# A change to a kernel

A Trainium2 kernel in raw Bass. Each change is traced through the code before it is run; then its result is given, and at the end why.

## The inputs

From the reference program:

~~~python
kernel_name = 'mk_gnn_resnorm_d4_gnn_r16_1fafc5'
~~~

The reference program's inputs, by name, type and shape:

~~~text
x: float32 [3125, 96]
src: int32 [53125]
dst: int32 [53125]
edge_attr_32: float32 [53125, 32]
L1_gnn_W1_msg: float32 [96, 96]
L1_gnn_W1_edge: float32 [32, 96]
L1_gnn_W1_root: float32 [96, 96]
L1_gnn_b1: float32 [96]
L1_gnn_W2_msg: float32 [96, 96]
L1_gnn_W2_edge: float32 [32, 96]
L1_gnn_W2_root: float32 [96, 96]
L1_gnn_b2: float32 [96]
L3_gnn_W1: float32 [96, 96]
L3_gnn_b1: float32 [96]
L3_gnn_gn_weight: float32 [96]
L3_gnn_gn_bias: float32 [96]
L3_gnn_gn_mean_scale: float32 [96]
L3_gnn_W2: float32 [96, 96]
L3_gnn_b2: float32 [96]
~~~

## The kernel

This version passes the check below. Parts that the changes do not touch are left out, as marked.

~~~python
import concourse.bass as bass
from concourse import mybir
from contextlib import ExitStack, contextmanager
F32 = mybir.dt.float32
F16 = mybir.dt.float16
BF16 = mybir.dt.bfloat16
I32 = mybir.dt.int32
ALU = mybir.AluOpType
ACT = mybir.ActivationFunctionType
X_AXIS = mybir.AxisListType.X
N, F, E = 3125, 96, 53125
P = 125
T = N // P
C = E // P
SRC_MID = N // 2
# ... lines 16 to 19 left out
K = 128
W = 25
S = P // W
NW = N // W
WK = -(-E // (NW * K))
WIN = WK * K
HOTW = T * W + 1
ATW = N + 3
BLK = 4
BANK = 512
G = 5
GE = G * P
HB = 5
EPS = 1e-5
ET = 128
NE_T = 416
EP = NE_T * ET
CH = 104
GT = 4
# ... lines 39 to 51 stand in the diff
    def __call__(self, ins):
        self.n += 1
        ins.then_inc(self.sem, 1)
        self.eng.wait_ge(self.sem, self.n)
@contextmanager
def phase_semaphores(nc):
    made = []
    def sem(name):
        made.append(nc.alloc_semaphore(name=name))
        return made[-1]
    yield sem
    nc.clear_and_free_semaphores(made)
    nc.all_engine_barrier()
def build(nc, x, src, dst, src_cols, ea_t, w, out):
    top = ExitStack()
    with top:
        def keep(name, shape, dt):
            return top.enter_context(nc.sbuf_tensor(name, shape, dt))
        def sem(name):
            return top.enter_context(nc.semaphore(name))
        at = keep("counts", [P, T, ATW], F16)
# ... lines 73 to 83 left out
        y_d = nc.dram_tensor("messages", (N, 2 * F), F16).ap()
        root_d = nc.dram_tensor("root_parked", (P, T, F), F32).ap()
        scan_d = nc.dram_tensor("running_max", (EP, F), F32).ap()
        ctx = dict(nc=nc, sem=sem, at=at, ident=ident, ident16=ident16, dinv=dinv, dinv_lo=dinv_lo, dsqrt=dsqrt,
                   has_in=has_in, end_idx=end_idx, start_f=start_f, ev_d=ev_d, mask_d=mask_d, src_d=src_d, y_d=y_d,
                   root_d=root_d, scan_d=scan_d, w=w, src_cols=src_cols)
# ... lines 90 to 102 stand in the diff
            edge_conv(ctx, "c1", "W1_edge", y1)
        with ExitStack() as st:
            y2 = st.enter_context(nc.sbuf_tensor("y2", [P, T, 2 * F], F16))
            with ExitStack() as s2:
                c1 = s2.enter_context(nc.sbuf_tensor("c1", [P, T, F], F32))
# ... lines 108 to 113 left out
        with ExitStack() as st:
            hs = hop_state(ctx, st, "l2")
# ... lines 116 to 125 left out
def build_counts(c, src, dst, xs, x):
    nc = c["nc"]
    with ExitStack() as st:
        def sb(name, shape, dt):
            return st.enter_context(nc.sbuf_tensor(name, shape, dt))
        tab = dict(iota=sb("iota", [K, HOTW], F16), wbase=sb("wbase", [K, NW], F32), start_i=sb("start_i", [1, NW], I32),
                   start=sb("start", [1, NW + 1], F32), further=sb("further", [1, 3], I32))
# ... lines 133 to 136 left out
def edge_values(c, st, src, dst, tab, xs, x):
    nc, sem, ident = c["nc"], c["sem"], c["ident"]
    def sb(name, shape, dt):
        return st.enter_context(nc.sbuf_tensor(name, shape, dt))
# ... lines 141 to 156 left out
    before = sb("before", [P, S, NW], F32)
# ... lines 158 to 160 left out
    ps = st.enter_context(nc.psum_tensor("hist_ps", [128, BANK], F32))
    ps2 = st.enter_context(nc.psum_tensor("start_ps", [128, BANK], F32))
    ps3 = st.enter_context(nc.psum_tensor("index_ps", [128, BANK], F32))
    s_dst, s_src, s_prev, s_iota, s_ch = (sem(f"k_{n}") for n in ("dst", "src", "prev", "iota", "chain"))
    s_zero, s_by_f, s_turned = (sem(f"k_{n}") for n in ("zero", "by_f", "turned"))
    s_x, s_cols, s_ev, s_mask, s_hot, s_hist, s_part, s_start, s_store = (
        sem(f"k_{n}") for n in ("x", "cols", "ev", "mask", "hot", "hist", "part", "start", "store"))
    dst_v, src_v = (a.rearrange("(p c) -> p c", p=P) for a in (dst, src))
    ev_flat = c["ev_d"].rearrange("e a -> (e a)")
    with nc.Block() as block:
# ... lines 171 to 258 left out
            v.tensor_copy(tab["further"][:, :], count[:, 0:3])
# ... lines 260 to 268 left out
            v.tensor_copy(c["idx_all"][:, :], ps3[:, 0:NE_T])
        @block.tensor
        def _(pe):
            pe.wait_ge(s_hot, 1)
            for g in range(C // G):
                last = pe.matmul(ps[0:P, 0:G * S], hot_t[:, g * G:(g + 1) * G, :].rearrange("p c t -> p (c t)"),
                                 hot_s[:, g * G:(g + 1) * G, :].rearrange("p c s -> p (c s)"),
                                 start=(g == 0), stop=(g == C // G - 1))
            last.then_inc(s_hist, 1)
            pe.wait_ge(s_part, 1)
            for b in range(S):
                last = pe.matmul(ps2[0:1, 0:NW], hist[:, b:b + 1], before[:, b, :], start=(b == 0), stop=(b == S - 1))
            last.then_inc(s_start, 1)
            pe.wait_ge(s_by_f, 1)
            for i in range(GT):
                last = pe.transpose(ps3[0:ET, i * CH:(i + 1) * CH], by_tile_f[:, i, :], ident[0:CH, 0:CH])
            last.then_inc(s_turned, 1)
def table_rounds(c, st, sem, tab):
    nc, at, iota, wbase, start_i = c["nc"], c["at"], tab["iota"], tab["wbase"], tab["start_i"]
    def sb(name, shape, dt):
        return st.enter_context(nc.sbuf_tensor(name, shape, dt))
    hot = sb("hot", [K, S, WK, HOTW], F16)
# ... lines 291 to 294 left out
    ones = sb("deg_ones", [P, 2], F16)
    ps = st.enter_context(nc.psum_tensor("count_ps", [128, 3, 2, BANK], F32))
    ps_deg = st.enter_context(nc.psum_tensor("deg_ps", [128, BANK], F32))
# ... lines 298 to 308 stand in the diff
    POOL_WINDOW = 2
    STEPS = 5
    def pieces(w_slot):
        for b, (lo, hi) in enumerate(((0, FIRST // W), (FIRST // W, T))):
            yield slice(lo, hi), ps[0:P, w_slot, b, 0:(hi - lo) * W].rearrange("p (h d) -> p h d", d=W)
    def products(pe, w_slot, lows, hots):
        for k in range(WK):
            for b, (lo, hi) in enumerate(((0, FIRST), (FIRST, T * W))):
                last = pe.matmul(ps[:, w_slot, b, 0:hi - lo], lows[:, k, :], hots[:, k, lo:hi],
# ... lines 318 to 328 left out
    with nc.Block() as block:
        def load(eng, q, n):
            first = eng.value_load(start_i[0:1, bass.ds(n, 1)], min_val=0, max_val=E)
            eng.dma_start(win[:, bass.ds(n, 1), :, :].rearrange("p o k a -> p (o k a)"),
                          edges_from(first)).then_inc(s_win[q], 16)
        def load_next(eng, q, t):
            eng.wait_ge(s_win[q], 16 * t)
            eng.sem_inc(s_gate, 1)
            load(eng, q, t * S + q)
        @block.sync
        def _(sp):
# ... lines 340 to 361 stand in the diff
        def _(pool):
# ... lines 363 to 382 stand in the diff
        def _(v):
            v.memset(at[:, :, N:ATW], 0.0)
            def steps_of(t):
                edges = [win[:, bass.ds(t * S, S), :, a] for a in range(3)]
                return key_steps(v, edges, bc(wbase[:, bass.ds(t * S, S)], WK), key_n[:, :, :], out_by[:, :, :], far[:, :, :])
            def step(now):
                for make in now:
                    last = make()
                last.then_inc(s_step, 1)
            def tile(t, more):
                v.wait_ge(s_step, STEPS * t + STEPS)
                v.wait_ge(s_low, S * t + 1)
                v.wait_ge(s_hot, S * t + 1)
                v.tensor_copy(lkey[:, :, :], out_by[:, :, :])
                v.tensor_copy(key[:, :, :], key_n[:, :, :]).then_inc(s_key, 1)
                v.wait_ge(s_key, t + 1)
                nxt = steps_of(t + 1) if more else None
                for q in range(S):
                    v.wait_ge(s_bank, S * t + q + 1)
                    for k in range(WK):
                        last = v.tensor_scalar(hot[:, q, k, :], iota[:, :], key[:, q, k:k + 1], None, ALU.is_equal)
                    v.wait_ge(s_low, S * t + q + 2)
                    v.tensor_scalar(low[:, q, :, :], low[:, q, :, :], 0.0, None, ALU.is_equal).then_inc(s_hot, 1)
                    if more:
                        if q == 0:
                            for r in range(S):
                                v.wait_ge(s_win[r], 16 * t + 32)
                        v.wait_ge(s_step, STEPS * (t + 1) + q)
                        step(next(nxt))
            v.sem_inc(s_low, 1)
            v.sem_inc(s_hot, 1)
# ... lines 414 to 423 left out
        def _(pe):
            with pe.Fori(0, T) as t:
                for q in range(S):
                    n = t * S + q
                    pe.wait_ge(s_flush, n + (S + 1 - ago[q]))
                    pe.wait_ge(s_hot, n + 2)
# ... lines 430 to 451 stand in the diff
    def rounds_and_windows(eng, on_round, on_window):
        n_round = eng.value_load(further[0:1, 0:1], min_val=1, max_val=E // WIN)
        n_window = eng.value_load(further[0:1, 1:2], min_val=1, max_val=NW)
        with eng.Fori(0, n_round) as r:
# ... lines 456 to 458 left out
    with nc.Block() as block:
        @block.sync
        def _(sp):
            def on_round(r):
                sp.wait_ge(s_round, 2 * r + 2)
                sp.sem_inc(s_gate, 1)
            def on_window(n, m):
                sp.wait_ge(s_added, m + 1)
                sp.sem_inc(s_gate, 1)
# ... lines 468 to 522 left out
def degrees(c):
    nc, sem, at, ident = c["nc"], c["sem"], c["at"], c["ident"]
    with ExitStack() as st:
        def sb(name, shape, dt):
            return st.enter_context(nc.sbuf_tensor(name, shape, dt))
# ... lines 528 to 531 left out
        ps2 = st.enter_context(nc.psum_tensor("end_ps", [128, BANK], F32))
# ... lines 533 to 538 left out
        with nc.Block() as block:
# ... lines 540 to 556 left out
            def _(v):
# ... lines 558 to 562 left out
                v.tensor_scalar(loops[:, :], deg[:, :], 1.0, None, ALU.add).then_inc(s_sq, 1)
# ... lines 564 to 573 left out
                v.scalar_tensor_tensor(c["dsqrt"][:, :], loops[:, :], 1.0 / LO, c["dinv"][:, :], ALU.mult, ALU.mult)
                v.wait_ge(s_end, 1)
                ch(v.tensor_scalar(e[:, :], ps2[0:P, 0:T], 1.0, 0.0, ALU.subtract, ALU.max))
# ... lines 577 to 591 stand in the diff
        nc = c["nc"]
        self.sq = sq
        self.mean, self.var, self.y, self.e = (
            st.enter_context(nc.sbuf_tensor(f"{tag}_{k}", [P, n], F32)) for k in ("mean", "var", "y", "e"))
        self.s_mid, self.s_sq, self.s_var, self.s_root = (c["sem"](f"{tag}_{k}") for k in ("mid", "sq", "var", "root"))
        self.groups = 0
    def vector(self, v, ch, g, h):
# ... lines 599 to 604 left out
        v.tensor_tensor(x, x, bc(mean, F), ALU.subtract).then_inc(self.s_mid, 1)
        v.wait_ge(self.s_sq, g + 1)
        ch(v.reduce_sum(var, sq, X_AXIS))
        v.tensor_scalar(var, var, 1.0 / F, EPS, ALU.mult, ALU.add).then_inc(self.s_var, 1)
# ... lines 609 to 612 left out
    def scalar(self, act, g):
        act.wait_ge(self.s_mid, g + 1)
        act.activation(self.sq, self.xs[:, g * self.n:(g + 1) * self.n, :], ACT.Square).then_inc(self.s_sq, 1)
        act.wait_ge(self.s_var, g + 1)
        act.activation(self.y[:, :], self.var[:, :], ACT.Sqrt).then_inc(self.s_root, 1)
def newton(v, ch, y, e, d):
    ch(v.tensor_tensor(e, y, y, ALU.mult))
# ... lines 620 to 628 stand in the diff
        s_ch, s_pre, s_prehi, s_cl, s_b = (sem(f"{tag}_{n}") for n in ("ch", "pre", "prehi", "cl", "b"))
        s_pe, s_clo, s_w, s_uf, s_hi, s_u = (sem(f"{tag}_{n}") for n in ("pe", "clo", "w", "uf", "hi", "u"))
        s_out, s_stored = sem(f"{tag}_out"), sem(f"{tag}_stored")
        rn = RowNorm(c, st, f"{tag}_n", norm, u[tail % 2][:, 0:G, :].bitcast(F32)) if norm is not None else None
        b_sb = st.enter_context(nc.sbuf_tensor(f"{tag}_bias", [P, F], F32)) if bias else None
        def program(eng, one):
            if pairs:
                with eng.Fori(0, pairs) as i:
                    for hop in range(2):
                        for t in range(T):
                            one(hop, t, i * (2 * T) + (hop * T + t + 1), False)
            for hop in range(tail):
                for t in range(T):
                    one(hop, t, (2 * pairs + hop) * T + t + 1, hop == tail - 1)
        with nc.Block() as block:
# ... lines 644 to 651 stand in the diff
                    for g in range(NG):
                        sp.wait_ge(s_out, g + 1)
                        sp.dma_start(node_view(out)[:, g * G:(g + 1) * G, :], norm[:, g * G:(g + 1) * G, :]).then_inc(s_stored, 16)
                    sp.wait_ge(s_stored, 16 * NG)
            @block.tensor
            def _(pe):
                def one(hop, t, n, last_hop):
                    pe.wait_ge(s_w, n)
                    for k in range(T):
                        if t == 0:
                            pe.wait_ge(s_u, n + k)
                        last = pe.matmul(ps[:, t % HB, 0:2 * F], at[:, k, t * P:t * P + 128], u[hop][:, k, :],
                                         start=(k == 0), stop=(k == T - 1))
                    last.then_inc(s_pe, 1)
                program(pe, one)
            @block.scalar
            def _(act):
                for g in range(NG):
# ... lines 670 to 676 stand in the diff
                    act.wait_ge(s_pe, n)
# ... lines 678 to 687 stand in the diff
                ch = Chain(v, s_ch)
                dinv = c["dinv"]
                for g in range(NG + 1):
                    if g < NG:
                        gs = slice(g * G, (g + 1) * G)
                        v.tensor_tensor(uf[:, gs, :], x0[:, gs, :], bc(c["dinv_lo"][:, gs], F), ALU.mult).then_inc(s_pre, 1)
                    if g:
                        gs = slice((g - 1) * G, g * G)
                        v.wait_ge(s_prehi, g)
                        v.scalar_tensor_tensor(u[0][:, gs, F:2 * F], u[0][:, gs, 0:F], -LO, uf[:, gs, :],
                                               ALU.mult, ALU.add).then_inc(s_u, G)
# ... lines 699 to 705 stand in the diff
                    gs = slice(g * G, (g + 1) * G)
                    ch(v.tensor_tensor(uf[:, gs, :], uf[:, gs, :], bc(c["dsqrt"][:, gs], F), ALU.mult))
                    if bias:
                        ch(v.tensor_tensor(uf[:, gs, :], uf[:, gs, :], b_sb[:, :].unsqueeze(1).to_broadcast([P, G, F]), ALU.add))
                    if rn:
                        rn.vector(v, ch, g, uf[:, gs, :]).then_inc(s_out, 1)
                def one(hop, t, n, last_hop):
                    b = t % HB
                    v.wait_ge(s_clo, n)
# ... lines 715 to 727 stand in the diff
    nc, sem, ident = c["nc"], c["sem"], c["ident"]
    m = 2 * F if w2 else F
# ... lines 730 to 733 left out
    with ExitStack() as st:
        def sb(name, shape, dt=F32):
            return st.enter_context(nc.sbuf_tensor(f"{tag}_{name}", shape, dt))
# ... lines 737 to 744 left out
        pt = st.enter_context(nc.psum_tensor(f"{tag}_pt", [128, 3, BANK], F32))
        py = st.enter_context(nc.psum_tensor(f"{tag}_py", [128, 4, BANK], F32))
        s_w, s_scaled, s_t, s_c, s_y, s_hi, s_o, s_st, s_ch, s_n, s_m = (
            sem(f"{tag}_{n}") for n in ("w", "scaled", "t", "c", "y", "hi", "o", "st", "ch", "n", "m"))
# ... lines 749 to 755 left out
        with nc.Block() as block:
# ... lines 757 to 807 left out
                def copy(i):
                    r = turns[i]
                    act.wait_ge(s_t, i + 1)
                    a = dict(accum_out=part[:, i:i + 1]) if graph_norm else {}
                    act.activation(xt[0:F, r.start * P:r.stop * P], pt[0:F, i % 3, 0:len(r) * P], ACT.Copy, **a).then_inc(s_c, 1)
# ... lines 813 to 840 left out
            def _(v):
# ... lines 842 to 847 left out
                if graph_norm:
# ... lines 849 to 856 left out
                    v.sem_inc(s_m, 1)
# ... lines 858 to 861 left out
                    v.scalar_tensor_tensor(col[:, 5:6], col[:, 0:1], col[:, 4:5], par[:, 1:2], ALU.mult, ALU.add).then_inc(s_m, 1)
                group = 0
                for b, r in enumerate(batches):
# ... lines 865 to 867 left out
                    if w2:
                        v.wait_ge(s_hi, b + 1)
# ... lines 870 to 874 left out
def edge_conv(c, tag, w_edge, y):
    nc, ident, ident16, ea_d = c["nc"], c["ident"], c["ident16"], c["ea_d"]
    idx_all = c["idx_all"]
# ... lines 878 to 894 stand in the diff
        back = sb("back", [ET, 2, GT * F], F32)
        wf = back[:, 0, 0:F]
        we = sb("we", [AE, F], F16)
        srcs = sb("srcs", [P, TE], F16)
        off = sb("offset_srcs", [P, TE], F16)
        hot = sb("hot", [P, RING, TE], F16)
# ... lines 901 to 903 left out
        tr = st.enter_context(nc.psum_tensor(f"{tag}_tr", [128, 2, BANK], F32))
        s_w, s_wf, s_we, s_init, s_zero, s_idx, s_msg, s_scan, s_tr, s_back, s_gate, s_srcs, s_off, s_hot, s_took, s_evac = (
            sem(f"{tag}_{n}") for n in ("w", "wf", "we", "init", "zero", "idx", "msg", "scan", "tr", "back", "gate", "srcs",
                                        "off", "hot", "took", "evac"))
# ... lines 908 to 913 stand in the diff
                def load_srcs(i, width):
                    sp.wait_ge(s_off, i + 1)
                    sp.sem_inc(s_gate, 1)
                    sp.dma_start(srcs[:, 0:width], c["src_d"][:, bass.ds(i * (IT * ET) + FROM_POOL * ET, width)]
                                 .to_broadcast([P, width])).then_inc(s_srcs, 16)
                def load_group(i, g, width):
                    n = i * GT + g
# ... lines 921 to 937 stand in the diff
            def _(pool):
                for s in (s_msg, s_scan, s_tr, s_back):
                    pool.sem_inc(s, GT)
                pool.sem_inc(s_off, 1)
                for s in s_st:
# ... lines 943 to 984 stand in the diff
                    n = i * GT + g
                    pe.wait_ge(s_back, n + (GT - 1))
                    pe.wait_ge(s_scan, n + (GT + 1))
                    for j in range(GT):
                        last = pe.transpose(tr[0:ET, g % 2, j * F:(j + 1) * F], scanned[0:F, g % 2, j * ET:(j + 1) * ET], ident[0:F, 0:F])
# ... lines 990 to 1010 stand in the diff
            @block.vector
            def _(v):
                def one_hots(i, h, took=None):
# ... lines 1014 to 1021 stand in the diff
                    k = g % 2
                    v.wait_ge(s_mk[k], 32 * i + 16 * (g // 2) + 16)
                    v.wait_ge(s_tr, n + (GT - 1))
                    v.wait_ge(s_scan, n + GT)
# ... lines 1026 to 1066 stand in the diff
                    act.wait_ge(s_srcs, 16 * i + 16)
                    act.activation(off[:, :], srcs[:, :], ACT.Identity, bias=lane[:, 0:1]).then_inc(s_off, 1)
                def evacuate(i):
                    act.wait_ge(s_took, i * NC + NC)
                    act.wait_ge(s_msg, i * GT + GT)
                    for b in range(NB):
                        n = min(2, TAKEN - 2 * b)
                        last = act.activation(gat[:, FROM_POOL + 2 * b:FROM_POOL + 2 * b + n, :],
                                              acc[:, b, 0:n * 2 * F].rearrange("p (j f) -> p j f", f=2 * F), ACT.Copy)
                    last.then_inc(s_evac, 1)
                def send_back(i, g):
                    n = i * GT + g
                    act.wait_ge(s_st[g % 2], 32 * i + 16 * (g // 2) + 16)
                    act.wait_ge(s_tr, n + (GT + 1))
                    act.activation(back[:, g % 2, :], tr[0:ET, g % 2, 0:GT * F], ACT.Copy, scale=1.0 / YS).then_inc(s_back, 1)
# ... lines 1082 to 1101 stand in the diff
    def __init__(self, c, st, tag, res):
        self.c, self.res = c, res
        self.root = st.enter_context(c["nc"].sbuf_tensor(f"{tag}_root", [P, T, F], F32))
        self.s_maxima = [c["sem"](f"{tag}_maxima{g}") for g in range(T // G)]
        self.s_root, self.s_ready = c["sem"](f"{tag}_root"), c["sem"](f"{tag}_ready")
    def gpsimd(self, pool):
        for t in range(T):
            pool.indirect_dma_start(out=self.res[:, t, :], out_offset=None, in_=self.c["scan_d"],
                                    in_offset=bass.IndirectOffsetOnAxis(ap=self.c["end_idx"][:, t:t + 1], axis=0),
                                    ).then_inc(self.s_maxima[t // G], 16)
    def sync(self, sp):
        sp.dma_start(self.root[:, :, :], self.c["root_d"]).then_inc(self.s_root, 16)
    def vector(self, v, ch, g):
# ... lines 1115 to 1120 left out
        v.sem_inc(self.s_ready, 1)
def conv_result(c, tag, res, norm):
    nc, sem = c["nc"], c["sem"]
# ... lines 1124 to 1170 left out
~~~

## The check

Each version is built for the chip and then run in the instruction-level simulator with its race detector on. The run must end, and the outputs must be finite and agree with the reference within bounds. A version can fail by a data race, a semaphore race, a deadlock, NaN or inf, wrong values, a read of memory that it has not written, or a refusal by the build. The simulator fills memory that was never written with NaN and refuses most reads of bytes that still belong to an earlier tile. The race detector takes semaphore waits and drains, with what follows from them, as order. Queue order serves between TensorE's matmuls and transposes, except in the row-tile case below; on another engine it does not order a compute instruction's write after an earlier compute instruction's read, whatever the distance. It also counts as data races, when nothing orders them, two engines on one PSUM bank and 32-partition quadrant, reads included; two matmuls from different row tiles of one tiling mode into one bank and quadrant; and two Pool instructions in which different Q7 cores both read or both write the same 16 partitions, the cores being counted from each operand's start partition. A wait on an engine's compute instruction covers its earlier compute instructions. Most reads of SBUF or PSUM bytes last written under another tensor's name are refused, padding included.

## Change 1, to the kernel above

~~~diff
--- before.py
+++ after.py
@@ -39,13 +39,13 @@
 GW = GT * ET
 IT = 16
 N_IT = NE_T // IT
-FROM_POOL = 12
-CHUNK = 5
-RING = 13
+FROM_POOL = 11
+CHUNKS = (range(0, 5), range(5, 9), range(9, 13), range(13, 17), range(17, 21), range(21, 25))
+NC = len(CHUNKS)
+RING = 2 * max(len(r) for r in CHUNKS)
 AE = 4 * 32
-PREP = 800
-NPREP = 32 * E // (P * PREP)
-PREP_AT = 2300
+NPREP = 25
+PREP = 32 * E // (P * NPREP)
 class Chain:
     def __init__(self, eng, sem):
         self.eng, self.sem, self.n = eng, sem, 0
@@ -90,13 +90,13 @@
         xs = keep("x_state", [P, T, F], F32)
         ctx["idx_all"] = keep("idx_all", [ET, NE_T], I32)
         ctx["ea_t"] = ea_t
-        ctx["ea_d"] = nc.dram_tensor("attr_halves", (AE, E), F16).ap()
+        ctx["ea_d"] = nc.dram_tensor("attr_halves", (2, 32, E), F16).ap()
         ctx["deg"] = keep("deg", [P, T], F32)
         build_counts(ctx, src, dst, xs, x)
         degrees(ctx)
         with ExitStack() as st:
-            hs = hop_state(ctx, st, "l0")
-            hops(ctx, "l0", hs, xs, 1.0, 0.0, 0, 2, norm=xs)
+            hs = hop_state(ctx, st, "l0", teleports=False)
+            hops(ctx, "l0", hs, xs, 1.0, 0.0, 0, 2, norm=xs, halves=AttrHalves(ctx, st, "l0a"))
         with ExitStack() as st:
             y1 = st.enter_context(nc.sbuf_tensor("y1", [P, T, 2 * F], F16))
             node_product(ctx, "c1w", xs, "W1_msg", "W1_root", "b1", y16=y1)
@@ -298,11 +298,6 @@
     s_gate, s_step, s_key, s_low, s_hot, s_bank, s_flush, s_one, s_deg = (
         sem(f"t_{n}") for n in ("gate", "step", "key", "low", "hot", "bank", "flush", "one", "deg"))
     s_win = [sem(f"t_win{q}") for q in range(S)]
-    s_raw, s_ahi, s_alo, s_halves = (sem(f"t_{n}") for n in ("raw", "attr_hi", "attr_lo", "halves"))
-    raw = at[:, 0:2, PREP_AT:PREP_AT + PREP].bitcast(F32)
-    a_hi, a_lo = (at[:, k, PREP_AT:PREP_AT + PREP].rearrange("p (s c) -> p s c", s=2) for k in (2, 3))
-    raw_v = c["ea_t"].rearrange("r e -> (r e)").rearrange("(p c) -> p c", p=P)
-    half_v = [c["ea_d"][32 * k:32 * k + 32, :].rearrange("r e -> (r e)").rearrange("(p c) -> p c", p=P) for k in range(4)]
     slot = [q % 3 for q in range(S)]
     ago = [2, 2, 3, 3, 3]
     FIRST = BLK * P
@@ -340,22 +335,7 @@
             mine = [q for q in range(S) if q != POOL_WINDOW]
             for q in mine:
                 load(sp, q, q)
-            def halves(t):
-                sp.wait_ge(s_alo, t + 1)
-                for k in range(4):
-                    sp.dma_start(half_v[k][:, bass.ds(t * PREP, PREP)].rearrange("p (s c) -> p s c", s=2),
-                                 (a_hi, a_lo)[k % 2]).then_inc(s_halves, 16)
-            sp.dma_start(raw, raw_v[:, 0:PREP].rearrange("p (s c) -> p s c", s=2)).then_inc(s_raw, 16)
-            with sp.Fori(1, NPREP) as t:
-                for q in mine:
-                    load_next(sp, q, t)
-                halves(t - 1)
-                sp.dma_start(raw, raw_v[:, bass.ds(t * PREP, PREP)].rearrange("p (s c) -> p s c", s=2)).then_inc(s_raw, 16)
-            with sp.Fori(NPREP, NPREP + 1) as t:
-                for q in mine:
-                    load_next(sp, q, t)
-                halves(t - 1)
-            with sp.Fori(NPREP + 1, T) as t:
+            with sp.Fori(1, T) as t:
                 for q in mine:
                     load_next(sp, q, t)
         @block.gpsimd
@@ -363,20 +343,15 @@
             pool.sem_inc(s_bank, S)
             pool.sem_inc(s_flush, S)
             load(pool, POOL_WINDOW, POOL_WINDOW)
-            def tile(t, more, prep=False):
+            def tile(t, more):
                 if more:
                     load_next(pool, POOL_WINDOW, t + 1)
                 for q in range(S):
-                    if prep and q == 1:
-                        pool.wait_ge(s_ahi, t + 1)
-                        pool.tensor_tensor(a_lo, raw, a_hi, ALU.subtract).then_inc(s_alo, 1)
                     pool.wait_ge(s_bank, S * t + q + 1)
                     pool.wait_ge(s_key, t + 1)
                     pool.tensor_tensor(low[:, q, :, :], iota[:, 0:128].unsqueeze(1).to_broadcast([K, WK, 128]),
                                        bc(lkey[:, q, :], 128), ALU.subtract).then_inc(s_low, 1)
-            with pool.Fori(0, NPREP) as t:
-                tile(t, True, True)
-            with pool.Fori(NPREP, T - 1) as t:
+            with pool.Fori(0, T - 1) as t:
                 tile(t, True)
             tile(T - 1, False)
         @block.vector
@@ -430,22 +405,13 @@
                     products(pe, slot[q], low[:, q, :, :], hot[:, q, :, :]).then_inc(s_bank, 1)
         @block.scalar
         def _(act):
-            def evacuate(t):
+            with act.Fori(0, T) as t:
                 for q in range(S):
                     n = t * S + q
                     act.wait_ge(s_bank, n + (S + 1))
                     for i, (tiles, counts) in enumerate(pieces(slot[q])):
                         last = act.copy(at[:, tiles, bass.ds(n * W, W)], counts)
                     last.then_inc(s_flush, 1)
-            act.sem_inc(s_halves, 64)
-            with act.Fori(0, NPREP) as t:
-                act.wait_ge(s_raw, 16 * t + 16)
-                act.wait_ge(s_halves, 64 * t + 64)
-                act.copy(a_hi, raw).then_inc(s_ahi, 1)
-                evacuate(t)
-            act.wait_ge(s_halves, 64 * (NPREP + 1))
-            with act.Fori(NPREP, T) as t:
-                evacuate(t)
     s_round, s_load, s_do, s_hot2, s_bank2, s_added, s_whole = (
         sem(f"r_{n}") for n in ("round", "load", "do", "hot", "bank", "added", "whole"))
     further, start = tab["further"], tab["start"]
@@ -577,15 +543,52 @@
                 v.tensor_copy(c["end_idx"][:, :], e[:, :])
 def row_vector(c, name, n):
     return c["w"][name].rearrange("(o f) -> o f", o=1).to_broadcast([n, F])
-def hop_state(c, st, tag):
+def hop_state(c, st, tag, teleports=True):
     nc = c["nc"]
     def sb(name, shape, dt):
         return st.enter_context(nc.sbuf_tensor(f"{tag}_{name}", shape, dt))
-    wide = sb("wide", [P, N], F32)
-    return dict(u=[sb("u0", [P, T, 2 * F], F16), sb("u1", [P, T, 2 * F], F16)], uf=sb("uf", [P, T, F], F32),
-                wide=wide, xa=wide[:, 0:T * F].rearrange("p (t f) -> p t f", f=F),
-                clo=wide[:, T * F:(T + HB) * F].rearrange("p (b f) -> p b f", f=F),
-                cf=sb("cf", [P, T], F32), cl=sb("cl", [P, T], F32))
+    h = dict(u=[sb("u0", [P, T, 2 * F], F16), sb("u1", [P, T, 2 * F], F16)], uf=sb("uf", [P, T, F], F32),
+             cf=sb("cf", [P, T], F32), cl=sb("cl", [P, T], F32))
+    if teleports:
+        wide = sb("wide", [P, N], F32)
+        h.update(wide=wide, xa=wide[:, 0:T * F].rearrange("p (t f) -> p t f", f=F),
+                 clo=wide[:, T * F:(T + HB) * F].rearrange("p (b f) -> p b f", f=F))
+    else:
+        h.update(clo=sb("clo", [P, HB, F], F32))
+    return h
+class AttrHalves:
+    def __init__(self, c, st, tag):
+        def sb(name, dt):
+            return st.enter_context(c["nc"].sbuf_tensor(f"{tag}_{name}", [P, 2, PREP], dt))
+        self.raw, self.hi, self.lo = sb("raw", F32), sb("hi", F16), sb("lo", F16)
+        self.s_raw, self.s_stored = ([c["sem"](f"{tag}_{n}{k}") for k in range(2)] for n in ("raw", "stored"))
+        self.s_hi, self.s_lo = c["sem"](f"{tag}_hi"), c["sem"](f"{tag}_lo")
+        self.from_d = c["ea_t"].rearrange("r e -> (r e)").rearrange("(p c) -> p c", p=P)
+        self.to_d = [c["ea_d"][k, :, :].rearrange("r e -> (r e)").rearrange("(p c) -> p c", p=P) for k in range(2)]
+    def sync(self, sp):
+        def load(n):
+            sp.dma_start(self.raw[:, n % 2, :], self.from_d[:, n * PREP:(n + 1) * PREP]).then_inc(self.s_raw[n % 2], 16)
+        load(0)
+        load(1)
+        for n in range(NPREP):
+            sp.wait_ge(self.s_lo, n + 1)
+            for to, half in zip(self.to_d, (self.hi, self.lo)):
+                sp.dma_start(to[:, n * PREP:(n + 1) * PREP], half[:, n % 2, :]).then_inc(self.s_stored[n % 2], 16)
+            if n + 2 < NPREP:
+                load(n + 2)
+        for k in range(2):
+            sp.wait_ge(self.s_stored[k], 32 * len(range(k, NPREP, 2)))
+    def scalar(self, act, n):
+        act.wait_ge(self.s_raw[n % 2], 16 * (n // 2) + 16)
+        if n >= 2:
+            act.wait_ge(self.s_stored[n % 2], 32 * (n // 2))
+        act.copy(self.hi[:, n % 2, :], self.raw[:, n % 2, :]).then_inc(self.s_hi, 1)
+    def gpsimd(self, pool):
+        for n in range(NPREP):
+            pool.wait_ge(self.s_hi, n + 1)
+            if n >= 2:
+                pool.wait_ge(self.s_stored[n % 2], 32 * (n // 2))
+            pool.tensor_tensor(self.lo[:, n % 2, :], self.raw[:, n % 2, :], self.hi[:, n % 2, :], ALU.subtract).then_inc(self.s_lo, 1)
 class RowNorm:
     def __init__(self, c, st, tag, xs, sq, n=G):
         self.c, self.xs, self.n = c, xs, n
@@ -620,9 +623,10 @@
     ch(v.tensor_tensor(e, e, d, ALU.mult))
     ch(v.tensor_scalar(e, e, -0.5, 1.5, ALU.mult, ALU.add))
     ch(v.tensor_tensor(y, y, e, ALU.mult))
-def hops(c, tag, h, x0, keep, teleport, pairs, tail, norm=None, bias=None, out=None):
+def hops(c, tag, h, x0, keep, teleport, pairs, tail, norm=None, bias=None, out=None, halves=None):
     nc, sem, at = c["nc"], c["sem"], c["at"]
-    u, uf, xa, clo, cf, cl = (h[n] for n in ("u", "uf", "xa", "clo", "cf", "cl"))
+    u, uf, clo, cf, cl = (h[n] for n in ("u", "uf", "clo", "cf", "cl"))
+    xa = h["xa"] if teleport else None
     NG = T // G
     with ExitStack() as st:
         ps = st.enter_context(nc.psum_tensor(f"{tag}_ps", [128, HB, BANK], F32))
@@ -644,8 +648,12 @@
             @block.gpsimd
             def _(pool):
                 pool.sem_inc(s_w, HB)
+                if halves:
+                    halves.gpsimd(pool)
             @block.sync
             def _(sp):
+                if halves:
+                    halves.sync(sp)
                 if bias:
                     sp.dma_start(b_sb[:, :], row_vector(c, bias, P)).then_inc(s_b, 16)
                 if out is not None:
@@ -670,7 +678,8 @@
                     gs = slice(g * G, (g + 1) * G)
                     act.wait_ge(s_pre, g + 1)
                     act.activation(u[0][:, gs, 0:F], uf[:, gs, :], ACT.Copy, scale=1.0 / LO).then_inc(s_prehi, 1)
-                act.activation(xa, uf[:, :, :], ACT.Copy, scale=teleport).then_inc(s_prehi, 1)
+                if xa is not None:
+                    act.activation(xa, uf[:, :, :], ACT.Copy, scale=teleport).then_inc(s_prehi, 1)
                 act.wait_ge(s_cl, 1)
                 def one(hop, t, n, last_hop):
                     b = t % HB
@@ -678,10 +687,15 @@
                     act.wait_ge(s_w, n)
                     act.activation(clo[:, b, :], ps[0:P, b, F:2 * F], ACT.Copy, scale=cl[:, t:t + 1]).then_inc(s_clo, 1)
                     if not last_hop:
-                        act.wait_ge(s_uf, n)
+                        if xa is not None:
+                            act.wait_ge(s_uf, n)
+                        else:
+                            act.wait_ge(s_w, n + HB)
                         act.activation(u[(hop + 1) % 2][:, t, 0:F], uf[:, t, :], ACT.Copy, scale=1.0 / LO).then_inc(s_hi, 1)
                     elif rn and t % G == G - 1:
                         rn.scalar(act, t // G)
+                    if halves and (hop * T + t) % 2 == 1:
+                        halves.scalar(act, (hop * T + t) // 2)
                 program(act, one)
             @block.vector
             def _(v):
@@ -699,7 +713,7 @@
                 ch(v.scalar_tensor_tensor(cf[:, :], dinv[:, :], LO * keep, dinv[:, :], ALU.mult, ALU.mult))
                 v.tensor_scalar(cl[:, :], cf[:, :], 1.0 / LO, None, ALU.mult).then_inc(s_cl, 1)
                 v.wait_ge(s_cl, 1)
-                v.wait_ge(s_prehi, NG + 1)
+                v.wait_ge(s_prehi, NG + 1 if xa is not None else NG)
                 if bias:
                     v.wait_ge(s_b, 16)
                 def finish(g):
@@ -715,13 +729,15 @@
                     v.scalar_tensor_tensor(uf[:, t, :], ps[0:P, b, 0:F], cf[:, t:t + 1], clo[:, b, :],
                                            ALU.mult, ALU.add).then_inc(s_w, 1)
                     v.wait_ge(s_w, n + HB)
-                    v.tensor_tensor(uf[:, t, :], uf[:, t, :], xa[:, t, :], ALU.add).then_inc(s_uf, 1)
+                    if xa is not None:
+                        v.tensor_tensor(uf[:, t, :], uf[:, t, :], xa[:, t, :], ALU.add).then_inc(s_uf, 1)
                     if not last_hop:
                         v.wait_ge(s_hi, n)
                         v.scalar_tensor_tensor(u[(hop + 1) % 2][:, t, F:2 * F], u[(hop + 1) % 2][:, t, 0:F], -LO,
                                                uf[:, t, :], ALU.mult, ALU.add).then_inc(s_u, 1)
                     elif t % G == G - 1:
-                        v.wait_ge(s_uf, n)
+                        if xa is not None:
+                            v.wait_ge(s_uf, n)
                         finish(t // G)
                 program(v, one)
 def node_product(c, tag, xs, w1, w2=None, bias=None, hs=None, graph_norm=False, y16=None, conv=None):
@@ -878,17 +894,18 @@
     TAKEN = IT - FROM_POOL
     TE = TAKEN * ET
     NB = -(-TAKEN // 2)
-    NC = T // CHUNK
+    HALF = RING // 2
     last_it = N_IT - 1
     LEFT = E - (EP - GW)
     LEFT_TAKEN = E - (EP - TE)
-    by_dma = [[j for j in range(GT) if g * GT + j < FROM_POOL] for g in range(GT)]
+    by_dma = [list(range(g * GT, min(g * GT + GT, FROM_POOL))) for g in range(-(-FROM_POOL // GT))]
+    from_dma = [min(GT, max(0, FROM_POOL - g * GT)) for g in range(GT)]
     with ExitStack() as st:
         sem = st.enter_context(phase_semaphores(nc))
         def sb(name, shape, dt):
             return st.enter_context(nc.sbuf_tensor(f"{tag}_{name}", shape, dt))
         gat = sb("gathered", [ET, IT, 2 * F], F16)
-        idx = sb("idx", [ET, GT, GT], I32)
+        idx = sb("idx", [ET, IT], I32)
         scanned = sb("scanned", [F, 2, GW], F32)
         attr = sb("attr", [AE, 2, GW], F16)
         mk = sb("mask", [F, 2, GW], BF16)
@@ -908,6 +925,7 @@
         s_gat = [sem(f"{tag}_gat{g}") for g in range(GT)]
         s_ea, s_mk, s_st = ([sem(f"{tag}_{n}{k}") for k in range(2)] for n in ("ea", "mk", "st"))
         scan_v = c["scan_d"].rearrange("(g j p) f -> g p j f", j=GT, p=ET)
+        halves_v = ea_d.rearrange("h r e -> (h r) e")
         with nc.Block() as block:
             @block.sync
             def _(sp):
@@ -921,17 +939,22 @@
                     k = g % 2
                     sp.wait_ge(s_msg, n + (GT - 1))
                     sp.sem_inc(s_gate, 1)
-                    sp.dma_start(attr[:, k, 0:width], ea_d[:, bass.ds(n * GW, width)]).then_inc(s_ea[k], 16)
+                    for q in (0, AE // 2):
+                        sp.dma_start(attr[q:q + AE // 2, k, 0:width], halves_v[:, bass.ds(n * GW, width)]).then_inc(s_ea[k], 16)
                     sp.wait_ge(s_scan, n + (GT - 1))
                     sp.sem_inc(s_gate, 1)
                     sp.dma_start(mk[:, k, 0:width], c["mask_d"][:, bass.ds(n * GW, width)].to_broadcast([F, width])).then_inc(s_mk[k], 16)
                 for k in range(4):
                     sp.dma_start(wf[32 * k:32 * k + 32, :], c["w"][w_edge]).then_inc(s_w, 16)
-                with sp.Fori(0, last_it) as i:
-                    load_srcs(i, TE)
+                load_srcs(0, TE)
+                with sp.Fori(0, last_it - 1) as i:
+                    load_srcs(i + 1, TE)
                     for g in range(GT):
                         load_group(i, g, GW)
                 load_srcs(last_it, LEFT_TAKEN)
+                with sp.Fori(last_it - 1, last_it) as i:
+                    for g in range(GT):
+                        load_group(i, g, GW)
                 for g in range(GT):
                     load_group(last_it, g, LEFT if g == GT - 1 else GW)
             @block.gpsimd
@@ -943,42 +966,55 @@
                     pool.sem_inc(s, 16)
                 pool.iota(lane[:, :], pattern=[[0, 1]], base=0, channel_multiplier=-1,
                           allow_small_or_imprecise_dtypes=True).then_inc(s_init, 1)
-                with pool.Fori(0, N_IT) as i:
-                    for g in range(GT):
-                        if not by_dma[g]:
-                            continue
+                def copy_index(i, j):
+                    pool.tensor_copy(idx[:, j:j + 1], idx_all[:, bass.ds(i * IT + j, 1)]).then_inc(s_idx, 1)
+                def body(i, more):
+                    for g, tiles in enumerate(by_dma):
+                        after = by_dma[g + 1] if g + 1 < len(by_dma) else by_dma[0]
+                        after_i = i if g + 1 < len(by_dma) else i + 1
                         n = i * GT + g
-                        pool.wait_ge(s_msg, n + 1)
-                        pool.wait_ge(s_idx, n + 1)
+                        pool.wait_ge(s_msg, n + 2 if g + 1 < len(by_dma) else i * GT + GT + 1)
+                        pool.wait_ge(s_idx, i * FROM_POOL + tiles[-1] + 1)
                         pool.sem_inc(s_gate, 1)
-                        for j in by_dma[g]:
+                        share = [after[k::len(tiles)] for k in range(len(tiles))]
+                        for j, copies in zip(tiles, share):
                             pool.indirect_dma_start(
-                                out=gat[:, g * GT + j, :], out_offset=None, in_=c["y_d"],
-                                in_offset=bass.IndirectOffsetOnAxis(ap=idx[:, g, j:j + 1], axis=0),
+                                out=gat[:, j, :], out_offset=None, in_=c["y_d"],
+                                in_offset=bass.IndirectOffsetOnAxis(ap=idx[:, j:j + 1], axis=0),
                             ).then_inc(s_gat[g], 16)
+                            if more or after_i is i:
+                                for k in copies:
+                                    copy_index(after_i, k)
+                for j in by_dma[0]:
+                    copy_index(0, j)
+                with pool.Fori(0, last_it) as i:
+                    body(i, True)
+                body(last_it, False)
             @block.tensor
             def _(pe):
                 def messages(i, g):
                     n = i * GT + g
                     k = g % 2
                     pe.wait_ge(s_scan, n + (GT - 1))
-                    pe.wait_ge(s_ea[k], 32 * i + 16 * (g // 2) + 16)
+                    pe.wait_ge(s_ea[k], 64 * i + 32 * (g // 2) + 32)
                     pe.matmul(msg[0:F, k, :], we[:, :], attr[:, k, :], start=True, stop=False)
-                    if by_dma[g]:
-                        pe.wait_ge(s_gat[g], 16 * len(by_dma[g]) * i + 16 * len(by_dma[g]))
-                    if len(by_dma[g]) < GT:
-                        pe.wait_ge(s_evac, i + 1)
+                    if from_dma[g]:
+                        pe.wait_ge(s_gat[g], 16 * from_dma[g] * i + 16 * from_dma[g])
+                    if from_dma[g] < GT:
+                        pe.wait_ge(s_evac, i + 2)
                     for j in range(GT):
                         to, row = msg[0:F, k, j * ET:(j + 1) * ET], gat[:, g * GT + j, :]
                         pe.matmul(to, row[:, 0:F], ident16[:, :], start=False, stop=False)
                         last = pe.matmul(to, row[:, F:2 * F], ident16[:, :], start=False, stop=(j == GT - 1))
                     last.then_inc(s_msg, 1)
                 def take(i, h):
+                    if h == 0:
+                        pe.wait_ge(s_evac, i + 1)
                     pe.wait_ge(s_hot, i * NC + h + 1)
-                    for t in range(h * CHUNK, (h + 1) * CHUNK):
+                    for k, t in enumerate(CHUNKS[h]):
                         for j in range(TAKEN):
                             last = pe.matmul(acc[:, j // 2, j % 2 * (2 * F):(j % 2 + 1) * (2 * F)],
-                                             hot[:, t % RING, j * ET:(j + 1) * ET], y[:, t, :],
+                                             hot[:, h % 2 * HALF + k, j * ET:(j + 1) * ET], y[:, t, :],
                                              start=(t == 0 and j % 2 == 0), stop=(t == T - 1), skip_group_check=True)
                     last.then_inc(s_took, 1)
                 def turn_back(i, g):
@@ -990,21 +1026,27 @@
                     last.then_inc(s_tr, 1)
                 def body(i, more):
                     messages(i, 0)
-                    take(i, 1)
-                    take(i, 2)
+                    if more:
+                        take(i + 1, 0)
+                        take(i + 1, 1)
                     messages(i, 1)
-                    take(i, 3)
                     turn_back(i, 0)
-                    take(i, 4)
+                    if more:
+                        take(i + 1, 2)
+                        take(i + 1, 3)
                     messages(i, 2)
                     turn_back(i, 1)
                     messages(i, 3)
                     if more:
-                        take(i + 1, 0)
+                        take(i + 1, 4)
                     turn_back(i, 2)
+                    if more:
+                        take(i + 1, 5)
                     turn_back(i, 3)
                 pe.wait_ge(s_we, 2)
-                take(0, 0)
+                pe.sem_inc(s_evac, 1)
+                for h in range(NC):
+                    take(0, h)
                 with pe.Fori(0, last_it) as i:
                     body(i, True)
                 body(last_it, False)
@@ -1014,8 +1056,8 @@
                     v.wait_ge(s_off, i + 2)
                     if took is not None:
                         v.wait_ge(s_took, took)
-                    for t in range(h * CHUNK, (h + 1) * CHUNK):
-                        last = v.tensor_scalar(hot[:, t % RING, :], off[:, :], float(t * P - SRC_MID), None, ALU.is_equal)
+                    for k, t in enumerate(CHUNKS[h]):
+                        last = v.tensor_scalar(hot[:, h % 2 * HALF + k, :], off[:, :], float(t * P - SRC_MID), None, ALU.is_equal)
                     last.then_inc(s_hot, 1)
                 def scan(i, g):
                     n = i * GT + g
@@ -1026,41 +1068,38 @@
                     v.wait_ge(s_msg, n + (GT + 1))
                     v.tensor_tensor_scan(scanned[0:F, k, :], mk[:, k, :], msg[0:F, k, :],
                                          scanned[0:F, 1 - k, GW - 1:GW], ALU.add, ALU.max).then_inc(s_scan, 1)
-                def next_indices(i, g):
-                    v.tensor_copy(idx[:, g, :], idx_all[:, bass.ds((i + 1) * IT + g * GT, GT)]).then_inc(s_idx, 1)
-                def body(i, more):
-                    one_hots(i, 2, i * NC + 1)
+                def body(i, more, further):
                     scan(i, 0)
                     if more:
-                        next_indices(i, 0)
-                    one_hots(i, 3, i * NC + 2)
+                        one_hots(i + 1, 2, (i + 1) * NC + 1)
+                        one_hots(i + 1, 3, (i + 1) * NC + 2)
                     scan(i, 1)
                     if more:
-                        next_indices(i, 1)
-                    one_hots(i, 4, i * NC + 3)
+                        one_hots(i + 1, 4, (i + 1) * NC + 3)
                     scan(i, 2)
                     if more:
-                        next_indices(i, 2)
-                        one_hots(i + 1, 0, i * NC + 4)
+                        one_hots(i + 1, 5, (i + 1) * NC + 4)
                     scan(i, 3)
-                    if more:
-                        next_indices(i, 3)
-                        one_hots(i + 1, 1, i * NC + 5)
+                    if further:
+                        one_hots(i + 2, 0, (i + 1) * NC + 5)
+                        one_hots(i + 2, 1, (i + 1) * NC + 6)
                 v.memset(scanned[0:F, 1, GW - 1:GW], 0.0).then_inc(s_zero, 1)
                 v.wait_ge(s_zero, 1)
-                for g in range(GT):
-                    v.tensor_copy(idx[:, g, :], idx_all[:, g * GT:(g + 1) * GT]).then_inc(s_idx, 1)
                 v.wait_ge(s_w, 64)
                 v.tensor_scalar(wf[:, :], wf[:, :], YS, None, ALU.mult).then_inc(s_wf, 1)
                 v.wait_ge(s_wf, 1)
                 v.tensor_copy(we[:, :], wf[:, :]).then_inc(s_we, 1)
                 v.wait_ge(s_we, 1)
                 v.tensor_tensor(we[64:AE, :], wf[64:AE, :], we[64:AE, :], ALU.subtract).then_inc(s_we, 1)
-                one_hots(0, 0)
-                one_hots(0, 1)
-                with v.Fori(0, last_it) as i:
-                    body(i, True)
-                body(last_it, False)
+                for h in range(NC):
+                    one_hots(0, h, h - 1 if h >= 2 else None)
+                one_hots(1, 0, NC - 1)
+                one_hots(1, 1, NC)
+                with v.Fori(0, last_it - 1) as i:
+                    body(i, True, True)
+                with v.Fori(last_it - 1, last_it) as i:
+                    body(i, True, False)
+                body(last_it, False, False)
             @block.scalar
             def _(act):
                 def offset_srcs(i):
@@ -1082,20 +1121,27 @@
                     act.wait_ge(s_back, n + (GT + 1))
                     act.dma_start(scan_v[bass.ds(n, 1), :, :, :].rearrange("o p j f -> (o p) j f"),
                                   back[:, g % 2, :].rearrange("p (j f) -> p j f", f=F)).then_inc(s_st[g % 2], 16)
-                def body(i, more):
+                def body(i, more, further):
                     send_back(i, 0)
+                    send_back(i, 1)
+                    if further:
+                        act.wait_ge(s_hot, (i + 2) * NC)
+                        offset_srcs(i + 2)
+                    send_back(i, 2)
                     if more:
-                        act.wait_ge(s_hot, i * NC + NC)
-                        offset_srcs(i + 1)
-                    evacuate(i)
-                    for g in range(1, GT):
-                        send_back(i, g)
+                        evacuate(i + 1)
+                    send_back(i, 3)
                 act.wait_ge(s_init, 1)
                 offset_srcs(0)
                 act.wait_ge(s_we, 2)
-                with act.Fori(0, last_it) as i:
-                    body(i, True)
-                body(last_it, False)
+                act.wait_ge(s_hot, NC)
+                offset_srcs(1)
+                evacuate(0)
+                with act.Fori(0, last_it - 1) as i:
+                    body(i, True, True)
+                with act.Fori(last_it - 1, last_it) as i:
+                    body(i, True, False)
+                body(last_it, False, False)
                 for k in range(2):
                     act.wait_ge(s_st[k], 16 * 2 * N_IT + 16)
 class ConvResult:
~~~

### Trace

1. Diff in order.
 - Constants: FROM_POOL 12→11, CHUNKS of 5,4,4,4,4,4 (sum 25 = T), NC=6, RING=10, NPREP=25, PREP=544.
 - `ea_d` goes from 128 rows to (2,32,E).
 - `l0` uses a hop state without `wide`, plus `AttrHalves`.
 - `table_rounds`: the attribute-halving code, its 4 semaphores and its scratch in `at` go.
 - `hop_state`: a separate `clo`. `AttrHalves`: raw/hi/lo with two slots each, 6 semaphores.
 - `hops`: `xa`, `s_uf` and one `s_prehi` become conditional; halves run on pool, sp and act.
 - `edge_conv`: `idx` flattened and filled by Pool; two DMAs per `attr`; takes, one-hots, offsets and evacuation moved one iteration ahead; `s_evac` starts at 1.

2. `table_rounds`. With the halves go the waits on `s_raw`, `s_halves`, `s_ahi`, `s_alo`. They guarded only `raw`, `a_hi`, `a_lo`, all gone. sp loads t=1..24, pool runs 0..23 then 24, act runs 0..24 with `s_bank >= n+6`. `s_bank`, `s_key`, `s_low` and `s_flush` keep their trip counts.

3. Size of the halves. 32·53125/125 = 13600 per partition = 25·544, so nothing is left over. Space: raw 4352 + hi 2176 + lo 2176 + clo 1920 = 10624 bytes against the dropped 12500.

4. Does act make 25 hi copies? `(hop*T+t) % 2 == 1` over 0..49 gives 1,3,..,49, so n=0..24. n=0 waits `s_raw[0]>=16`; pool waits `s_hi>=1`; sp waits `s_lo>=1`, stores hi and lo (+32), then loads n=2 into raw slot 0. `s_lo` follows pool's read of raw, and through `s_hi` act's read too. n=2: act and pool wait `s_stored[0]>=32`, both stores landed. n=24: `s_raw[0]>=208`, 13 loads; `s_stored[0]>=384`, 12 pairs. Final waits are 416 and 384. A semaphore never carries loads of two rounds in flight, since load n+2 follows full arrival of load n. The final waits plus block end put `ea_d` before its readers.

5. Can this stall the hops? sp issues loads 0 and 1 unconditionally; pool depends only on act's copies and the stores; each act copy depends on earlier rounds. No PE or Vector event is needed by sp or pool, so there is no cycle.

6. `hops` without `xa`. Is `uf` complete when act converts it? Vector's write increments `s_w`, preset to 5 by pool, so act's `s_w >= n+HB` means n Vector writes. Vector reads `uf` after the same wait, then after `s_hi >= n`. Next-hop write of `uf[:,t]`: act's read is covered by `s_hi`; Vector's own read increments `s_u`, which PE waits for before `s_pe`, act then `s_clo`, and Vector waits for that. The first-hop overwrite is covered the same way, and `s_prehi >= NG` covers act's prelude reads. `finish` in the last hop follows `s_w >= n+5`, covering its five tiles. `clo[b]` and bank b are reused after `s_w >= n`, i.e. use n-5 finished.

7. `attr`. "(h r) e" gives 64 rows hi, lo, loaded at partitions 0 and 64: hi, lo, hi, lo as before. Each group adds 32, two groups per slot per iteration: `64*i + 32*(g//2) + 32` gives 32, 64, then 96. Slot reuse waits `s_msg >= n+3`, message n-2 done.

8. Pool indices. by_dma = [0..3],[4..7],[8..10]. Prologue: `s_idx`=4. i=0 g=0 waits 4, copies 4..7 → 8. g=1 waits 8, copies 8..10 → 11. g=2 waits 11, copies [0,3],[1],[2] of i=1 → 15; i=1 g=0 waits 11+4=15. Does a copy overwrite an index that a gather still reads? Copying group g+1 needs message (i-1,g+1): `s_msg` = 4+4(i-1)+g+2 = n+2, the printed wait. After g=2 the copies need message (i,0): 4i+5, also printed. Those messages waited for full `s_gat`. Last iteration: `after_i is i` holds for g=0,1 only, so 26 is never indexed. The Trainium skill's GPSIMD page warns that successive Pool instructions do not synchronise the cores; here the copies start at partition 0 on every core alike, and `s_idx` is waited before the gathers. Pool touches SBUF only.

9. Hot ring. Chunk h uses slots `h%2*5+k`. one_hots(0,2) waits took 1, (0,5) waits 4, (1,0) waits 5 (chunk 4 taken), (1,1) waits 6. In the body, (i+1,2) waits 6(i+1)+1, ..., (i+2,1) waits 6(i+1)+6. Each is the take two chunks before, the last reader of that half. Size 10·640·2=12800 against 13312; `srcs` and `off` grow 256 each, net 0.

10. `acc`. TAKEN=5, NB=3; its allocation is left out, so whether it follows NB is not printed. With msg (two slots) and tr (2 banks) three fit in 8. j=4 starts its own bank; odd j finds bits cleared by the even one's start, as the PSUM page of the Trainium skill describes. evacuate(i) raises `s_evac` to i+2; take(i+1,0) waits i+2 and messages(i,2/3) wait i+2. take(0,0) waits 1, PE's own increment, before act can evacuate. evacuate(i+1) waits 6(i+2) takes and `s_msg` 4(i+1)+4, so `gat` 11..15 is free. It writes 11-12, 13-14, 15: complete.

11. Offsets and `srcs`. offset_srcs(i+2) waits `s_hot >= 6(i+2)`, every one-hot of i+1 finished with `off`. sp issues load_srcs(i+2) after groups(i), waiting `s_off >= i+3`, offset i+1 done. Last: 25·2048+1408=52608, +517 = 53125 = E; columns 517..639 keep load 24.

12. Cycle search in body(i). PE: m0, take0, take1, m1, turn0, take2, take3, m2, turn1, m3, take4, turn2, take5, turn3. Vector: scan0, hot2, hot3, scan1, hot4, scan2, hot5, scan3, next hot0/1.
 - take2 and take3 need hot2 and hot3, which need take0/1. hot4 needs take2; scan2 needs m2 and turn0. hot5 needs take3.
 - Act's offset wait needs hot5, which does not need turn2.
 - turn3 needs send1, issued before that wait. evacuate(i+1) needs take5 and m3, both before turn3.
 - Next hot0 needs offset(i+2), whose load follows groups(i), needing only m1 and scan1.
 Prologue: hot(0,5) needs take(0,3); offset(1) then feeds hot(1,0); evacuate(0) needs six takes. No cycle.
 Ends: i=23 prepares 25, i=24 evacuates 25, i=25 only scans and sends.

13. Weighing. No fault emerged. The riskiest new access is Pool's rewriting of `idx` beside gathers in flight, closed by `pool.wait_ge(s_msg, n + 2 if g + 1 < len(by_dma) else i * GT + GT + 1)`. Unprinted allocation lines and the semaphore total remain as doubt. The forecast is a pass.

Verdict before the run: it passes the check (chance of passing: 81 in 100).

### Result

The version passed the check. It also gave the right result on a Trainium2 chip.

## Why change 1 passed

A near version failed with a data race:

~~~text
RaceCondition: Single-core race (core 0)
WRITE(c1_pause) without proper synchronization with prior op WRITE(c1_pause) which is Pool instruction #203, but this WRITE is only synchronized with Pool instructions through #200.
Prior Instruction I-4693 :  PL Iota out=[dt.float16@c1_pause_set:[[128, 128], [1, 128]]] pattern=[[1, 128]] base=0 channel_multiplier=0 
Current Instruction I-4697 :  PL Iota out=[dt.float16@c1_pause_set:[[128, 128], [1, 128]]] pattern=[[1, 128]] base=0 channel_multiplier=0 
~~~

From that version to this one (the hunks that bear on the fault; 5 others are left out):

~~~diff
--- before.py
+++ after.py
@@ -905,6 +906,5 @@
             return st.enter_context(nc.sbuf_tensor(f"{tag}_{name}", shape, dt))
         gat = sb("gathered", [ET, IT, 2 * F], F16)
-        idx = sb("idx", [ET, GT, GT], I32)
-        pause = sb("pause", [128, 128], F16)
+        idx = sb("idx", [ET, IT], I32)
         scanned = sb("scanned", [F, 2, GW], F32)
         attr = sb("attr", [AE, 2, GW], F16)
@@ -967,19 +967,28 @@
                 pool.iota(lane[:, :], pattern=[[0, 1]], base=0, channel_multiplier=-1,
                           allow_small_or_imprecise_dtypes=True).then_inc(s_init, 1)
-                with pool.Fori(0, N_IT) as i:
-                    for g in range(GT):
-                        if not by_dma[g]:
-                            continue
+                def copy_index(i, j):
+                    pool.tensor_copy(idx[:, j:j + 1], idx_all[:, bass.ds(i * IT + j, 1)]).then_inc(s_idx, 1)
+                def body(i, more):
+                    for g, tiles in enumerate(by_dma):
+                        after = by_dma[g + 1] if g + 1 < len(by_dma) else by_dma[0]
+                        after_i = i if g + 1 < len(by_dma) else i + 1
                         n = i * GT + g
-                        pool.wait_ge(s_msg, n + 1)
-                        pool.wait_ge(s_idx, i * len([b for b in by_dma if b]) + (g + 1))
+                        pool.wait_ge(s_msg, n + 2 if g + 1 < len(by_dma) else i * GT + GT + 1)
+                        pool.wait_ge(s_idx, i * FROM_POOL + tiles[-1] + 1)
                         pool.sem_inc(s_gate, 1)
-                        for j in by_dma[g]:
+                        share = [after[k::len(tiles)] for k in range(len(tiles))]
+                        for j, copies in zip(tiles, share):
                             pool.indirect_dma_start(
-                                out=gat[:, g * GT + j, :], out_offset=None, in_=c["y_d"],
-                                in_offset=bass.IndirectOffsetOnAxis(ap=idx[:, g, j:j + 1], axis=0),
+                                out=gat[:, j, :], out_offset=None, in_=c["y_d"],
+                                in_offset=bass.IndirectOffsetOnAxis(ap=idx[:, j:j + 1], axis=0),
                             ).then_inc(s_gat[g], 16)
-                            pool.iota(pause[:, :], pattern=[[1, 128]], base=0, channel_multiplier=0,
-                                      allow_small_or_imprecise_dtypes=True)
+                            if more or after_i is i:
+                                for k in copies:
+                                    copy_index(after_i, k)
+                for j in by_dma[0]:
+                    copy_index(0, j)
+                with pool.Fori(0, last_it) as i:
+                    body(i, True)
+                body(last_it, False)
             @block.tensor
             def _(pe):
~~~

The place most easily broken is Pool's own writes between gathers. Here each goes to its own column, `idx[:, j:j + 1]`, so adjacent copies do not overlap, and each ends in `.then_inc(s_idx, 1)`. Column j is rewritten one iteration later, after Pool has passed `pool.wait_ge(s_idx, i * FROM_POOL + tiles[-1] + 1)`, which asks for 11i+4, 11i+8 and 11i+11: exactly the copies issued by then.

Gathers still reading a column are covered by the `s_msg` wait. It asks for n+2, which is message (i-1, g+1), or 4i+5, which is message (i, 0). Each such message waited for the full `s_gat` count.

The near version put `pool.iota(pause[:, :], ...)` after every gather. It had no increment, and always wrote the same [128, 128] bytes. The message names I-4693 and I-4697, both writing the pause tensor, with the later one synchronized only through Pool #200 while the earlier is #203. Likely they are neighbouring fillers of one group. The rule comes from the message: Pool's queue order alone did not order a write after a write. Both start at the same partition, so the GPSIMD page's stale case, a different core's partitions, is not this one, and the page has a core finish its share before the next instruction. The near version on a chip: not run.

The trace in hindsight. The forecast was right. Step 8 decided it: 4, 8, 11, 15 and the two `s_msg` cases recount correctly. It asked about copies against gathers, and did not separately ask about a copy over an earlier copy, the near version's fault; the `s_idx` waits it counted close that too.

Step 5 is false in "No PE or Vector event is needed by sp or pool": both wait on act's copies, which follow `act.wait_ge(s_pe, n)`. PE and Vector wait on act in turn, so a wait of act on the halves can hold them too. There is no cycle because each act copy waits only for a load and stores that are either unconditional (loads 0 and 1) or follow earlier act copies.

Step 10 rested on the left-out `acc` allocation. The result settles that doubt for the build, and the semaphore total.

To carry over. To check, when filler or copy instructions are put between Pool gathers: that two Pool writes to the same bytes have between them a wait that covers the earlier one, or an explicit drain, and that each rewritten index column waits for the gathers that read it.
